# A change to a kernel

A Trainium2 kernel in Tile. Each change is traced through the code before it is run; then its result is given, and at the end why.

## The inputs

From the reference program:

~~~python
kernel_name = 'mk_macaron_d1_jaxref_r8_235b13'
~~~

The reference program's inputs, by name, type and shape:

~~~text
L0_attn_x: float32 [8, 512, 128]
L0_attn_Wq: float32 [128, 1024]
L0_attn_Wk: float32 [128, 1024]
L0_attn_Wv: float32 [128, 1024]
L0_attn_Wproj: float32 [1024, 128]
L0_attn_q_rms_w: float32 [64]
L0_attn_k_rms_w: float32 [64]
L0_attn_omega: float32 [16]
L0_attn_u: float32 [16, 64]
L0_ffn_W1: float32 [512, 128]
L0_ffn_b1: float32 [512]
L0_ffn_W2: float32 [128, 512]
L0_ffn_b2: float32 [128]
L0_ffn_scale: float32 []
~~~

## The kernel

This version passes the check below.

~~~python
from contextlib import ExitStack
import concourse.bass as bass
import concourse.tile as tile
from concourse import mybir
from concourse.masks import make_identity
from concourse._compat import with_exitstack
F32 = mybir.dt.float32
F32R = mybir.dt.float32r
F16 = mybir.dt.float16
AF = mybir.ActivationFunctionType
ALU = mybir.AluOpType
AX = mybir.AxisListType
PSUM = bass.MemoryType.PSUM
@with_exitstack
def kernel_body(
    ctx: ExitStack,
    tc: tile.TileContext,
    x: bass.AP,
    wq: bass.AP,
    wk: bass.AP,
    wv: bass.AP,
    wproj: bass.AP,
    q_rms_w: bass.AP,
    k_rms_w: bass.AP,
    omega: bass.AP,
    u: bass.AP,
    w1: bass.AP,
    b1: bass.AP,
    w2: bass.AP,
    b2: bass.AP,
    scale: bass.AP,
    out: bass.AP,
):
    nc = tc.nc
    B, T, C = x.shape
    H, D = u.shape
    P = 128
    NT = T // P
    HG = 4
    NG = H // HG
    GW = HG * D
    HID = w1.shape[0]
    NHC = HID // P
    EPS = 1e-5
    AUG = 256.0
    GMAX = 255.0
    const = ctx.enter_context(tc.tile_pool(name="const", bufs=1))
    ident = const.tile([P, P], F32, name="ident")
    make_identity(nc, ident)
    nhalf = const.tile([P, 8], F32, name="nhalf")
    nc.vector.memset(nhalf, -0.5)
    phalf = const.tile([P, H], F32, name="phalf")
    nc.vector.memset(phalf, 0.5)
    xr = const.tile([P, B * NT, C], F32, name="xr")
    for b in range(B):
        nc.sync.dma_start(
            xr[:, b * NT : (b + 1) * NT, :],
            x[b].rearrange("(t p) c -> p t c", p=P),
        )
    def layernorm(pool, b):
        mv = pool.tile([P, NT, 2], F32, name="mv")
        for t in range(NT):
            st = pool.tile([P, 6], F32, name="st")
            nc.vector.bn_stats(st, xr[:, b * NT + t, :])
            nc.vector.bn_aggr(mv[:, t, :], st)
        rstd = pool.tile([P, NT], F32, name="rstd")
        nc.gpsimd.tensor_scalar(rstd, mv[:, :, 1], EPS, None, ALU.add)
        nc.gpsimd.tensor_tensor(rstd, rstd, nhalf[:, :NT], ALU.pow)
        xn = pool.tile([P, NT, C], F32, name="xn")
        for t in range(NT):
            nc.vector.tensor_scalar(
                xn[:, t, :], xr[:, b * NT + t, :], mv[:, t, 0:1], rstd[:, t : t + 1],
                ALU.subtract, ALU.mult,
            )
        return xn
    def transpose_split(pool, ps_pool, ps_tag, xn):
        pt = ps_pool.tile([P, NT, P], F32, tag=ps_tag, name="pt")
        for t in range(NT):
            nc.tensor.transpose(pt[:, t, :], xn[:, t, :], ident)
        ptf = pt.rearrange("p t c -> p (t c)")
        hi = pool.tile([P, T], F32R, name="xh")
        lo = pool.tile([P, T], F32R, name="xl")
        nc.scalar.copy(hi, ptf)
        nc.vector.tensor_tensor(lo, ptf, hi.bitcast(F32), ALU.subtract)
        return hi, lo
    def mm3(o, sh, sl, mh, ml, start=True, stop=True):
        nc.tensor.matmul(o, sh, mh, start=start, stop=False)
        nc.tensor.matmul(o, sh, ml, start=False, stop=False)
        nc.tensor.matmul(o, sl, mh, start=False, stop=stop)
    def residual(pool, ps_pool, ps_tag, b, ot):
        pt = ps_pool.tile([P, NT, P], F32, tag=ps_tag, name="pr")
        for t in range(NT):
            nc.tensor.transpose(pt[:, t, :], ot[:, t * P : (t + 1) * P], ident)
        nc.vector.tensor_tensor(
            xr[:, b * NT : (b + 1) * NT, :], pt, xr[:, b * NT : (b + 1) * NT, :], ALU.add
        )
    w1t = const.tile([P, HID], F32, name="w1t")
    w2t = const.tile([P, HID], F32, name="w2t")
    b1c = const.tile([P, NHC], F32, name="b1c")
    b2h = const.tile([P, 1], F32, name="b2h")
    scl = const.tile([P, 1], F32, name="scl")
    emask = const.tile([4, 4, P], F32, name="emask")
    with tc.tile_pool(name="wload", bufs=1) as wl, tc.tile_pool(
        name="wps", bufs=2, space=PSUM
    ) as wps:
        w1s = wl.tile([P, NHC, C], F32, name="w1s")
        nc.sync.dma_start(w1s, w1.rearrange("(k p) c -> p k c", p=P))
        w2s = wl.tile([P, HID], F32, name="w2s")
        nc.sync.dma_start(w2s, w2)
        with nc.allow_non_contiguous_dma(reason="bias columns"):
            nc.gpsimd.dma_start(b1c, b1.rearrange("(k p) -> p k", p=P))
            nc.gpsimd.dma_start(b2h, b2.rearrange("(p o) -> p o", o=1))
        nc.gpsimd.dma_start(scl, scale.partition_broadcast(P))
        nc.vector.tensor_scalar(b2h, b2h, 0.5, None, ALU.mult)
        pw1 = wps.tile([P, HID], F32, name="pw")
        for k in range(NHC):
            nc.tensor.transpose(pw1[:, k * P : (k + 1) * P], w1s[:, k, :], ident)
        nc.scalar.copy(w1t, pw1)
        pw2 = wps.tile([P, HID], F32, name="pw")
        for k in range(NHC):
            nc.tensor.transpose(
                pw2[:, k * P : (k + 1) * P], w2s[:, k * P : (k + 1) * P], ident
            )
        nc.scalar.copy(w2t, pw2)
    nc.gpsimd.memset(emask, 1.0)
    nc.gpsimd.affine_select(
        emask, emask, pattern=[[1, 4], [0, P]], base=0, channel_multiplier=-1,
        compare_op=ALU.is_equal, fill=0.0,
    )
    wqkh = const.tile([P, NG, 2, GW], F32R, name="wqkh")
    wqkl = const.tile([P, NG, 2, GW], F32R, name="wqkl")
    GV = GW + HG
    wvh = const.tile([P, NG, GV], F32R, name="wvh")
    wvl = const.tile([P, NG, GV], F32R, name="wvl")
    wph = const.tile([P, H // 2, C], F32R, name="wph")
    wpl = const.tile([P, H // 2, C], F32R, name="wpl")
    kw = const.tile([P, D], F32, name="kw")
    om = const.tile([P, H], F32, name="om")
    def attn_weights():
        with tc.tile_pool(name="aload", bufs=1) as wl:
            for n, src in ((0, wq), (1, wk)):
                s = wl.tile([P, NG, GW], F32, tag="ws", name="ws", bufs=2)
                nc.sync.dma_start(s, src.rearrange("c (g n) -> c g n", g=NG))
                nc.scalar.copy(wqkh[:, :, n, :], s)
                nc.vector.tensor_tensor(
                    wqkl[:, :, n, :], s, wqkh[:, :, n, :].bitcast(F32), ALU.subtract
                )
                if n == 1:
                    ub = wl.tile([P, H, D], F32, name="ub")
                    nc.gpsimd.dma_start(ub, u.partition_broadcast(P))
                    wqb = wl.tile([P, D], F32, name="wqb")
                    wkb = wl.tile([P, D], F32, name="wkb")
                    nc.gpsimd.dma_start(wqb, q_rms_w.partition_broadcast(P))
                    nc.gpsimd.dma_start(wkb, k_rms_w.partition_broadcast(P))
                    nc.vector.scalar_tensor_tensor(kw, wqb, 0.125, wkb, ALU.mult, ALU.mult)
                    usq = wl.tile([P, H, D], F32, name="usq")
                    nc.scalar.activation(usq, ub, AF.Square)
                    un = wl.tile([P, H], F32, name="un")
                    nc.vector.tensor_reduce(un, usq, AX.X, ALU.add)
                    nc.gpsimd.tensor_tensor(un, un, phalf, ALU.pow)
                    nc.gpsimd.tensor_scalar(un, un, 1e-6, None, ALU.max)
                    ur = wl.tile([P, H], F32, name="ur")
                    nc.vector.reciprocal(ur, un)
                    nc.vector.tensor_scalar(ur, ur, 0.125, None, ALU.mult)
                    nc.vector.tensor_tensor(
                        ub, ub, ur[:, :, None].to_broadcast([P, H, D]), ALU.mult
                    )
                    nc.vector.tensor_tensor(
                        ub, ub, wkb[:, None, :].to_broadcast([P, H, D]), ALU.mult
                    )
                    sv = s.rearrange("p g (h d) -> p (g h) d", d=D)
                    nc.vector.tensor_tensor(ub, ub, sv, ALU.mult)
                    gc = wl.tile([P, H], F32, name="gc")
                    nc.vector.tensor_reduce(gc, ub, AX.X, ALU.add)
                    gcv = gc.rearrange("p (g h) -> p g h", h=HG)
                    nc.vector.tensor_copy(wvh[:, :, GW:], gcv)
                    nc.vector.tensor_tensor(
                        wvl[:, :, GW:], gcv, wvh[:, :, GW:].bitcast(F32), ALU.subtract
                    )
            s = wl.tile([P, NG, GW], F32, tag="ws", name="ws", bufs=2)
            nc.sync.dma_start(s, wv.rearrange("c (g n) -> c g n", g=NG))
            nc.scalar.copy(wvh[:, :, :GW], s)
            nc.vector.tensor_tensor(
                wvl[:, :, :GW], s, wvh[:, :, :GW].bitcast(F32), ALU.subtract
            )
            sp = wl.tile([P, H // 2, C], F32, tag="ws", name="ws", bufs=2)
            nc.sync.dma_start(sp, wproj.rearrange("(k p) c -> p k c", p=P))
            nc.scalar.copy(wph, sp)
            nc.vector.tensor_tensor(wpl, sp, wph.bitcast(F32), ALU.subtract)
            ob = wl.tile([P, H], F32, name="ob")
            nc.gpsimd.dma_start(ob, omega.partition_broadcast(P))
            oa = wl.tile([P, H], F32, name="oa")
            nc.vector.scalar_tensor_tensor(oa, ob, -1.0, ob, ALU.mult, ALU.min)
            nc.scalar.activation(oa, oa, AF.Exp)
            nc.scalar.activation(oa, oa, AF.Ln, bias=1.0)
            nc.vector.scalar_tensor_tensor(om, ob, 0.0, oa, ALU.max, ALU.add)
            for h in range(H):
                nc.gpsimd.tensor_scalar(
                    om[:, h : h + 1], om[:, h : h + 1], 2.0 ** (-0.5 * (h + 1)), None, ALU.mult
                )
    def ffn_phase(last):
        with ExitStack() as c2:
            pool = c2.enter_context(tc.tile_pool(name="ffn", bufs=2))
            ps = c2.enter_context(tc.tile_pool(name="fps", bufs=2, space=PSUM))
            for b in range(B):
                xn = layernorm(pool, b)
                lt = pool.tile([4, 4, C], F32, name="lt")
                for n, r0 in enumerate((1, 2, 9, 10)):
                    nc.sync.dma_start(lt[:, n, :], xn[r0 : r0 + 7 : 2, 0, :])
                e1 = pool.tile([4, 4, P], F32, name="e1")
                nc.gpsimd.tensor_tensor(
                    e1, lt[:, 0:1, :].to_broadcast([4, 4, P]), emask, ALU.mult
                )
                e2 = pool.tile([4, 4, 4, 32], F32, name="e2")
                nc.gpsimd.tensor_tensor(
                    e2,
                    lt[:, 2, :].rearrange("q (r c) -> q c r", c=4)[:, :, None, :]
                    .to_broadcast([4, 4, 4, 32]),
                    emask[:, :, 0:32][:, None, :, :].to_broadcast([4, 4, 4, 32]),
                    ALU.mult,
                )
                eff = []
                for n, (ee, wt) in enumerate(
                    ((e1.rearrange("q a b -> q (a b)"), w1t),
                     (e2.rearrange("q a b c -> q (a b c)"), w2t))
                ):
                    pe = ps.tile([P, HID], F32, tag="lora", name="pe")
                    nc.tensor.matmul(pe, lt[:, 1 + 2 * n, :], ee, start=True, stop=True)
                    we = pool.tile([P, HID], F32, name=f"we{n}")
                    nc.vector.scalar_tensor_tensor(we, pe, scl, wt, ALU.mult, ALU.add)
                    weh = pool.tile([P, HID], F32R, name=f"weh{n}")
                    wel = pool.tile([P, HID], F32R, name=f"wel{n}")
                    nc.scalar.copy(weh, we)
                    nc.gpsimd.tensor_tensor(wel, we, weh.bitcast(F32), ALU.subtract)
                    eff.append((weh, wel))
                (w1h, w1l), (w2h, w2l) = eff
                xh, xl = transpose_split(pool, ps, "tp", xn)
                po = ps.tile([P, T], F32, tag="po", name="po")
                gs = []
                for k in range(NHC):
                    ph = ps.tile([P, T], F32, tag="ph", name="ph")
                    ks = slice(k * P, (k + 1) * P)
                    mm3(ph, w1h[:, ks], w1l[:, ks], xh, xl)
                    g = pool.tile([P, T], F32, name="g")
                    nc.scalar.activation(g, ph, AF.Gelu, bias=b1c[:, k : k + 1])
                    gh = pool.tile([P, T], F32R, name="gh", bufs=4)
                    gl = pool.tile([P, T], F32R, name="gl", bufs=4)
                    nc.vector.tensor_copy(gh, g)
                    nc.vector.tensor_tensor(gl, g, gh.bitcast(F32), ALU.subtract)
                    gs.append((gh, gl))
                for k in range(NHC):
                    ks = slice(k * P, (k + 1) * P)
                    gh, gl = gs[k]
                    mm3(po, w2h[:, ks], w2l[:, ks], gh, gl, start=(k == 0), stop=(k == NHC - 1))
                ot = pool.tile([P, T], F32, name="ot")
                nc.scalar.activation(ot, po, AF.Identity, bias=b2h, scale=0.5)
                residual(pool, ps, "tp", b, ot)
                if last:
                    nc.sync.dma_start(
                        out[b].rearrange("(t p) c -> p t c", p=P),
                        xr[:, b * NT : (b + 1) * NT, :],
                    )
    def attention_phase():
        with ExitStack() as c2:
            keep = c2.enter_context(tc.tile_pool(name="akeep", bufs=1))
            pool = c2.enter_context(tc.tile_pool(name="attn", bufs=2))
            psq = c2.enter_context(tc.tile_pool(name="psq", bufs=2, space=PSUM))
            pss = c2.enter_context(tc.tile_pool(name="pss", bufs=3, space=PSUM))
            psa = c2.enter_context(tc.tile_pool(name="psa", bufs=1, space=PSUM))
            psm = c2.enter_context(tc.tile_pool(name="psm", bufs=1, space=PSUM))
            psp = c2.enter_context(tc.tile_pool(name="psp", bufs=1, space=PSUM))
            NS = 2 * HG
            W1 = NS * 2 * D
            TW = 2 * W1
            flat = keep.tile([P, NT * (TW + 2)], F16, name="flat")
            nc.vector.memset(flat, 0.0)
            buf = flat[:, : NT * TW].rearrange("p (t x) -> p t x", t=NT)
            reg2 = buf[:, :, W1:].rearrange("p t (n s d) -> p t n s d", n=NS, s=2)
            aug, hi2 = reg2[:, :, :, 0, :], reg2[:, :, :, 1, :]
            def lo1(t):
                pitch = W1 // 2 + D
                w = buf[:, t, : 2 * pitch].rearrange("p (a x) -> p a x", a=2)
                w = w[:, :, : W1 // 2].rearrange("p a (n x) -> p a n x", n=HG)
                return w[:, :, :, :D]
            def hi1(t):
                w = buf[:, t, D : D + W1].rearrange("p (a x) -> p a x", a=2)
                w = w.rearrange("p a (n x) -> p a n x", n=HG)
                q, k = w[:, 0, :, :D], buf[:, t, W1 // 2 : W1].rearrange(
                    "p (n x) -> p n x", n=HG
                )[:, :, :D]
                return q, k
            diag = flat.rearrange("p (t x) -> p t x", t=NT)[:, :, W1 + HG * 2 * D : TW]
            diag = diag.rearrange("p t (n s) -> p t n s", n=HG)
            irow = keep.tile([P, NT, NT], F32, name="irow")
            nc.gpsimd.iota(
                irow, pattern=[[P, NT], [-P, NT]], base=0, channel_multiplier=1,
                allow_small_or_imprecise_dtypes=True,
            )
            prow = keep.tile([P, 1], F32, name="prow")
            nc.gpsimd.iota(
                prow, pattern=[[0, 1]], base=0, channel_multiplier=1,
                allow_small_or_imprecise_dtypes=True,
            )
            for n in range(HG):
                for half in range(2):
                    nc.vector.tensor_scalar(
                        aug[:, :, n, half : 2 * NT : 2], irow, 0.0, 1.0 / AUG,
                        ALU.max, ALU.mult,
                    )
                nc.vector.memset(aug[:, :, n, 2 * NT : 2 * NT + 2], 1.0)
            SB = 16
            NM = P // SB - 1
            m0 = 2 * NT + 2
            vm = keep.tile([P, 3, NM], F32, name="vm")
            nc.gpsimd.iota(
                vm[:, 0, :], pattern=[[-SB, NM]], base=-SB, channel_multiplier=1,
                allow_small_or_imprecise_dtypes=True,
            )
            nc.vector.tensor_scalar(vm[:, 1, :], vm[:, 0, :], 0.0, -30000.0, ALU.is_ge, ALU.mult)
            nc.vector.tensor_scalar(vm[:, 2, :], vm[:, 0, :], float(SB), None, ALU.is_lt)
            nc.vector.tensor_tensor(vm[:, 2, :], vm[:, 2, :], vm[:, 1, :], ALU.mult)
            nc.vector.tensor_scalar(vm[:, 1, :], vm[:, 0, :], 0.0, None, ALU.is_lt)
            for t in range(NT):
                for a in range(2):
                    nc.vector.tensor_copy(
                        aug[:, t, a * HG : (a + 1) * HG, m0 + t * NM : m0 + (t + 1) * NM],
                        vm[:, 1 + a, :][:, None, :].to_broadcast([P, HG, NM]),
                    )
            rall = keep.tile([P, B * H, NT], F32, name="rall")
            gall = keep.tile([P, B * NG, NT, HG], F32, name="gall")
            tc.keep_in_program_order(
                nc.scalar.preload_act_table_set("natural_log_exp_and_others")
            )
            xhl = {}
            st = {}
            pj = {}
            def prep(b, g):
                if g == 0:
                    xn = layernorm(pool, b)
                    xhl[b] = transpose_split(pool, psm, "m", xn)
                xh, xl = xhl[b]
                stk = pool.tile([P, NT, 2 * NS, P], F16, name="stk")
                v = pool.tile([P, NT, HG, D + 1], F32, name="v")
                nc.gpsimd.memset(v[:, :, :, D : D + 1], 1.0)
                lg = pool.tile([P, NT, HG], F32, name="lg")
                qks = []
                for t in range(NT):
                    tsl = slice(t * P, (t + 1) * P)
                    pq = psq.tile([P, NS, D], F32, tag="q", name="pq")
                    mm3(
                        pq.rearrange("p n d -> p (n d)"), xh[:, tsl], xl[:, tsl],
                        wqkh[:, g].rearrange("p a n -> p (a n)"),
                        wqkl[:, g].rearrange("p a n -> p (a n)"),
                    )
                    pv = psq.tile([P, GV], F32, tag="q", name="pv")
                    mm3(pv, xh[:, tsl], xl[:, tsl], wvh[:, g], wvl[:, g])
                    sq = pool.tile([P, NS, D], F32, name="sq")
                    nc.scalar.activation(sq, pq, AF.Square, scale=0.125)
                    ss = pool.tile([P, NS], F32, name="ss")
                    nc.vector.tensor_reduce(ss, sq, AX.X, ALU.add)
                    r = pool.tile([P, NS], F32, name="r")
                    nc.gpsimd.tensor_scalar(r, ss, EPS, None, ALU.add)
                    nc.gpsimd.tensor_tensor(r, r, nhalf[:, :NS], ALU.pow)
                    qk = pool.tile([P, NS, D], F32, name="qk")
                    nc.vector.tensor_tensor(
                        qk, pq, r[:, :, None].to_broadcast([P, NS, D]), ALU.mult
                    )
                    nc.gpsimd.tensor_tensor(
                        qk[:, HG:, :], qk[:, HG:, :],
                        kw[:, None, :].to_broadcast([P, HG, D]), ALU.mult,
                    )
                    h2 = hi2[:, t]
                    nc.scalar.copy(h2, qk)
                    hv = h2.rearrange("p (a n) d -> p a n d", a=2)
                    nc.vector.tensor_tensor(
                        lo1(t), qk.rearrange("p (a n) d -> p a n d", a=2), hv, ALU.subtract
                    )
                    for a, o in enumerate(hi1(t)):
                        nc.vector.tensor_copy(o, hv[:, a])
                    nc.scalar.copy(
                        v[:, t, :, :D], pv[:, :GW].rearrange("p (h d) -> p h d", d=D)
                    )
                    nc.vector.tensor_tensor(lg[:, t, :], pv[:, GW:], r[:, HG:], ALU.mult)
                la = pool.tile([P, NT, HG], F32, name="la")
                nc.vector.scalar_tensor_tensor(la, lg, -1.0, lg, ALU.mult, ALU.min)
                nc.scalar.activation(la, la, AF.Exp)
                nc.scalar.activation(la, la, AF.Ln, bias=1.0)
                nc.vector.scalar_tensor_tensor(la, lg, 0.0, la, ALU.max, ALU.add)
                ga = gall[:, b * NG + g]
                nc.gpsimd.tensor_tensor(
                    ga, la,
                    om[:, g * HG : (g + 1) * HG][:, None, :].to_broadcast([P, NT, HG]),
                    ALU.mult,
                )
                gm = pool.tile([P, NT, HG], F32, name="gm")
                nc.gpsimd.tensor_scalar(gm, ga, GMAX, -AUG, ALU.min, ALU.mult)
                nc.gpsimd.tensor_copy(diag[:, :, :, 0], gm)
                nc.gpsimd.tensor_tensor(diag[:, :, :, 1], gm, diag[:, :, :, 0], ALU.subtract)
                pg = pool.tile([P, NT, HG], F32, name="pg")
                nc.gpsimd.tensor_scalar(pg, gm, prow, -1.0 / AUG, ALU.mult, ALU.mult)
                ko = aug[:, :, HG:, :]
                nc.gpsimd.tensor_copy(ko[:, :, :, 2 * NT], pg)
                nc.gpsimd.tensor_tensor(
                    ko[:, :, :, 2 * NT + 1], pg, ko[:, :, :, 2 * NT], ALU.subtract
                )
                for t in range(NT):
                    nc.sync.dma_start_transpose(stk[:, t], buf[:, t, :])
                st[(b, g)] = (stk, v)
            def attend(b, g):
                stk, v = st.pop((b, g))
                def score(o, h, c):
                    for i in range(2):
                        nc.tensor.matmul(
                            o, stk[:, c, i * NS + HG + h, :], stk[:, c:, i * NS + h, :],
                            start=(i == 0), stop=(i == 1),
                        )
                for pr in range(HG // 2):
                    hA, hB = 2 * pr, 2 * pr + 1
                    units = [
                        ((hA, 0, 0),),
                        ((hA, 1, 0), (hA, 3, 3)),
                        ((hA, 2, 0), (hB, 2, 2)),
                        ((hB, 0, 0),),
                        ((hB, 1, 0), (hB, 3, 3)),
                    ]
                    loc = {}
                    for un in units:
                        sc = pss.tile([P, NT, P], F32, tag="s", name="sc")
                        pt = pool.tile([P, NT, P], F32, name="prob", bufs=8)
                        for h, c, o in un:
                            score(sc[:, o : o + NT - c, :], h, c)
                            loc[(h, c)] = (pt, o)
                        nc.scalar.activation(pt, sc, AF.Exp)
                        if len(un) == 1:
                            dg = pt[:, 0, :]
                            pat = [[1, P]]
                        else:
                            dg = pt[:, 0 : un[1][2] + 1 : un[1][2], :]
                            pat = [[0, 2], [1, P]]
                        nc.gpsimd.affine_select(
                            dg, dg, pattern=pat, base=0, channel_multiplier=-1,
                            compare_op=ALU.is_ge, fill=0.0,
                        )
                    yn = pool.tile([P, NT, 2, D], F32, name="yn")
                    for hh in range(2):
                        h = 2 * pr + hh
                        av = psa.tile([P, NT, D + 1], F32, tag="a", name="av")
                        for t in range(NT):
                            for c in range(t + 1):
                                pt, o = loc[(h, c)]
                                nc.tensor.matmul(
                                    av[:, t, :], pt[:, o + t - c, :], v[:, c, h, :],
                                    start=(c == 0), stop=(c == t),
                                )
                        rr = rall[:, b * H + g * HG + h, :]
                        nc.vector.reciprocal(rr, av[:, :, D])
                        nc.vector.tensor_tensor(
                            yn[:, :, hh, :], av[:, :, :D],
                            rr[:, :, None].to_broadcast([P, NT, D]), ALU.mult,
                        )
                    py = psm.tile([P, NT, P], F32, tag="m", name="py")
                    for t in range(NT):
                        nc.tensor.transpose(
                            py[:, t, :], yn[:, t].rearrange("p a d -> p (a d)"), ident
                        )
                    pyf = py.rearrange("p t c -> p (t c)")
                    yh = pool.tile([P, T], F32R, name="yh")
                    yl = pool.tile([P, T], F32R, name="yl")
                    nc.scalar.copy(yh, pyf)
                    nc.vector.tensor_tensor(yl, pyf, yh.bitcast(F32), ALU.subtract)
                    k = g * (HG // 2) + pr
                    if k == 0:
                        pj[b] = psp.tile([P, T], F32, tag="j", name="pj")
                    mm3(pj[b], wph[:, k, :], wpl[:, k, :], yh, yl,
                        start=(k == 0), stop=(k == H // 2 - 1))
                if g == NG - 1:
                    ot = pool.tile([P, T], F32, name="ot")
                    nc.scalar.copy(ot, pj.pop(b))
                    residual(pool, psm, "m", b, ot)
            us = [(b, g) for b in range(B) for g in range(NG)]
            prep(*us[0])
            for n, un in enumerate(us):
                if n + 1 < len(us):
                    prep(*us[n + 1])
                attend(*un)
    ffn_phase(False)
    attn_weights()
    attention_phase()
    ffn_phase(True)
_INS = [
    "L0_attn_x", "L0_attn_Wq", "L0_attn_Wk", "L0_attn_Wv", "L0_attn_Wproj",
    "L0_attn_q_rms_w", "L0_attn_k_rms_w", "L0_attn_omega", "L0_attn_u",
    "L0_ffn_W1", "L0_ffn_b1", "L0_ffn_W2", "L0_ffn_b2", "L0_ffn_scale",
]
_OUTS = [((8, 512, 128), "float32")]
def kernel(**inputs):
    import numpy as _np
    import concourse.bacc as _bacc
    import concourse.tile as _tile
    from concourse import mybir as _mybir
    from concourse.bass_utils import run_bass_kernel_spmd as _run
    nc = _bacc.Bacc("TRN2", target_bir_lowering=False, num_devices=1)
    arrays, args = {}, []
    for name in _INS:
        a = _np.ascontiguousarray(inputs[name])
        if a.ndim == 0:
            a = a.reshape(1)
        arrays[f"in_{name}_dram"] = a
        args.append(
            nc.dram_tensor(
                f"in_{name}_dram", a.shape, _mybir.dt.from_np(a.dtype), kind="ExternalInput"
            ).ap()
        )
    for i, (shape, dtype) in enumerate(_OUTS):
        dt = _mybir.dt.from_np(_np.dtype(dtype))
        args.append(nc.dram_tensor(f"out_{i}_dram", shape, dt, kind="ExternalOutput").ap())
    with _tile.TileContext(nc) as tc:
        kernel_body(tc, *args)
    r = _run(nc, [arrays], core_ids=[0])
    got = tuple(r.results[0][f"out_{i}_dram"] for i in range(len(_OUTS)))
    return got[0]
~~~

## The check

Each version is built for the chip and then run in the instruction-level simulator with its race detector on. The run must end, and the outputs must be finite and agree with the reference within bounds. A version can fail by a data race, a semaphore race, a deadlock, NaN or inf, wrong values, a read of memory that it has not written, or a refusal by the build. The simulator fills memory that was never written with NaN and refuses most reads of bytes that still belong to an earlier tile. Tile gives a tile its slot at its first write; tiles of one tag take their slots in the order in which the code first writes them, while other ready work may be reordered; a deadlock over slots is found when the kernel is built.

## Change 1, to the kernel above

~~~diff
--- before.py
+++ after.py
@@ -265,32 +265,39 @@
             keep = c2.enter_context(tc.tile_pool(name="akeep", bufs=1))
             pool = c2.enter_context(tc.tile_pool(name="attn", bufs=2))
             psq = c2.enter_context(tc.tile_pool(name="psq", bufs=2, space=PSUM))
-            pss = c2.enter_context(tc.tile_pool(name="pss", bufs=3, space=PSUM))
-            psa = c2.enter_context(tc.tile_pool(name="psa", bufs=1, space=PSUM))
+            pss = c2.enter_context(tc.tile_pool(name="pss", bufs=2, space=PSUM))
+            psa = c2.enter_context(tc.tile_pool(name="psa", bufs=2, space=PSUM))
             psm = c2.enter_context(tc.tile_pool(name="psm", bufs=1, space=PSUM))
             psp = c2.enter_context(tc.tile_pool(name="psp", bufs=1, space=PSUM))
             NS = 2 * HG
             W1 = NS * 2 * D
             TW = 2 * W1
-            flat = keep.tile([P, NT * (TW + 2)], F16, name="flat")
-            nc.vector.memset(flat, 0.0)
-            buf = flat[:, : NT * TW].rearrange("p (t x) -> p t x", t=NT)
-            reg2 = buf[:, :, W1:].rearrange("p t (n s d) -> p t n s d", n=NS, s=2)
-            aug, hi2 = reg2[:, :, :, 0, :], reg2[:, :, :, 1, :]
-            def lo1(t):
-                pitch = W1 // 2 + D
-                w = buf[:, t, : 2 * pitch].rearrange("p (a x) -> p a x", a=2)
-                w = w[:, :, : W1 // 2].rearrange("p a (n x) -> p a n x", n=HG)
-                return w[:, :, :, :D]
-            def hi1(t):
-                w = buf[:, t, D : D + W1].rearrange("p (a x) -> p a x", a=2)
-                w = w.rearrange("p a (n x) -> p a n x", n=HG)
-                q, k = w[:, 0, :, :D], buf[:, t, W1 // 2 : W1].rearrange(
-                    "p (n x) -> p n x", n=HG
-                )[:, :, :D]
-                return q, k
-            diag = flat.rearrange("p (t x) -> p t x", t=NT)[:, :, W1 + HG * 2 * D : TW]
-            diag = diag.rearrange("p t (n s) -> p t n s", n=HG)
+            NF = 2
+            m0 = 2 * NT + 2
+            SB = 16
+            NM = P // SB - 1
+            class Stack:
+                def __init__(self, n):
+                    flat = keep.tile([P, NT * (TW + 2)], F16, name=f"flat{n}")
+                    nc.vector.memset(flat, 0.0)
+                    self.buf = flat[:, : NT * TW].rearrange("p (t x) -> p t x", t=NT)
+                    reg2 = self.buf[:, :, W1:].rearrange(
+                        "p t (n s d) -> p t n s d", n=NS, s=2
+                    )
+                    self.aug, self.hi2 = reg2[:, :, :, 0, :], reg2[:, :, :, 1, :]
+                    diag = flat.rearrange("p (t x) -> p t x", t=NT)
+                    self.diag = diag[:, :, W1 + HG * 2 * D : TW].rearrange(
+                        "p t (n s) -> p t n s", n=HG
+                    )
+                def lo1(self, t):
+                    pitch = W1 // 2 + D
+                    w = self.buf[:, t, : 2 * pitch].rearrange("p (a x) -> p a x", a=2)
+                    w = w[:, :, : W1 // 2].rearrange("p a (n x) -> p a n x", n=HG)
+                    return w[:, :, :, :D]
+                def hi1(self, t):
+                    q = self.buf[:, t, : W1 // 2].rearrange("p (n x) -> p n x", n=HG)
+                    k = self.buf[:, t, W1 // 2 : W1].rearrange("p (n x) -> p n x", n=HG)
+                    return q[:, :, D:], k[:, :, :D]
             irow = keep.tile([P, NT, NT], F32, name="irow")
             nc.gpsimd.iota(
                 irow, pattern=[[P, NT], [-P, NT]], base=0, channel_multiplier=1,
@@ -301,16 +308,6 @@
                 prow, pattern=[[0, 1]], base=0, channel_multiplier=1,
                 allow_small_or_imprecise_dtypes=True,
             )
-            for n in range(HG):
-                for half in range(2):
-                    nc.vector.tensor_scalar(
-                        aug[:, :, n, half : 2 * NT : 2], irow, 0.0, 1.0 / AUG,
-                        ALU.max, ALU.mult,
-                    )
-                nc.vector.memset(aug[:, :, n, 2 * NT : 2 * NT + 2], 1.0)
-            SB = 16
-            NM = P // SB - 1
-            m0 = 2 * NT + 2
             vm = keep.tile([P, 3, NM], F32, name="vm")
             nc.gpsimd.iota(
                 vm[:, 0, :], pattern=[[-SB, NM]], base=-SB, channel_multiplier=1,
@@ -320,169 +317,246 @@
             nc.vector.tensor_scalar(vm[:, 2, :], vm[:, 0, :], float(SB), None, ALU.is_lt)
             nc.vector.tensor_tensor(vm[:, 2, :], vm[:, 2, :], vm[:, 1, :], ALU.mult)
             nc.vector.tensor_scalar(vm[:, 1, :], vm[:, 0, :], 0.0, None, ALU.is_lt)
-            for t in range(NT):
-                for a in range(2):
-                    nc.vector.tensor_copy(
-                        aug[:, t, a * HG : (a + 1) * HG, m0 + t * NM : m0 + (t + 1) * NM],
-                        vm[:, 1 + a, :][:, None, :].to_broadcast([P, HG, NM]),
-                    )
+            stacks = []
+            for f in range(NF):
+                sk = Stack(f)
+                stacks.append(sk)
+                for n in range(HG):
+                    for half in range(2):
+                        nc.vector.tensor_scalar(
+                            sk.aug[:, :, n, half : 2 * NT : 2], irow, 0.0, 1.0 / AUG,
+                            ALU.max, ALU.mult,
+                        )
+                    nc.vector.memset(sk.aug[:, :, n, 2 * NT : 2 * NT + 2], 1.0)
+                for t in range(NT):
+                    for a in range(2):
+                        nc.vector.tensor_copy(
+                            sk.aug[:, t, a * HG : (a + 1) * HG, m0 + t * NM : m0 + (t + 1) * NM],
+                            vm[:, 1 + a, :][:, None, :].to_broadcast([P, HG, NM]),
+                        )
             rall = keep.tile([P, B * H, NT], F32, name="rall")
             gall = keep.tile([P, B * NG, NT, HG], F32, name="gall")
             tc.keep_in_program_order(
                 nc.scalar.preload_act_table_set("natural_log_exp_and_others")
             )
+            plan = []
+            def at(slot, order, fn, *args):
+                plan.append((slot, order, len(plan), fn, args))
             xhl = {}
-            st = {}
+            U = {}
             pj = {}
-            def prep(b, g):
-                if g == 0:
-                    xn = layernorm(pool, b)
-                    xhl[b] = transpose_split(pool, psm, "m", xn)
+            def ln_a(b):
+                xhl[b] = layernorm(pool, b)
+            def ln_b(b):
+                xhl[b] = transpose_split(pool, psm, "m", xhl[b])
+            def prep_pq(n, b, g, t):
+                if t == 0:
+                    U[n] = dict(
+                        stk=pool.tile([P, NT, 2 * NS, P], F16, name="stk"),
+                        v=pool.tile([P, NT, HG, D + 1], F32, name="v", bufs=3),
+                        lg=pool.tile([P, NT, HG], F32, name="lg", bufs=3),
+                    )
+                    nc.gpsimd.memset(U[n]["v"][:, :, :, D : D + 1], 1.0)
                 xh, xl = xhl[b]
-                stk = pool.tile([P, NT, 2 * NS, P], F16, name="stk")
-                v = pool.tile([P, NT, HG, D + 1], F32, name="v")
-                nc.gpsimd.memset(v[:, :, :, D : D + 1], 1.0)
-                lg = pool.tile([P, NT, HG], F32, name="lg")
-                qks = []
-                for t in range(NT):
-                    tsl = slice(t * P, (t + 1) * P)
-                    pq = psq.tile([P, NS, D], F32, tag="q", name="pq")
-                    mm3(
-                        pq.rearrange("p n d -> p (n d)"), xh[:, tsl], xl[:, tsl],
-                        wqkh[:, g].rearrange("p a n -> p (a n)"),
-                        wqkl[:, g].rearrange("p a n -> p (a n)"),
-                    )
-                    pv = psq.tile([P, GV], F32, tag="q", name="pv")
-                    mm3(pv, xh[:, tsl], xl[:, tsl], wvh[:, g], wvl[:, g])
-                    sq = pool.tile([P, NS, D], F32, name="sq")
-                    nc.scalar.activation(sq, pq, AF.Square, scale=0.125)
-                    ss = pool.tile([P, NS], F32, name="ss")
-                    nc.vector.tensor_reduce(ss, sq, AX.X, ALU.add)
-                    r = pool.tile([P, NS], F32, name="r")
-                    nc.gpsimd.tensor_scalar(r, ss, EPS, None, ALU.add)
-                    nc.gpsimd.tensor_tensor(r, r, nhalf[:, :NS], ALU.pow)
-                    qk = pool.tile([P, NS, D], F32, name="qk")
-                    nc.vector.tensor_tensor(
-                        qk, pq, r[:, :, None].to_broadcast([P, NS, D]), ALU.mult
-                    )
-                    nc.gpsimd.tensor_tensor(
-                        qk[:, HG:, :], qk[:, HG:, :],
-                        kw[:, None, :].to_broadcast([P, HG, D]), ALU.mult,
-                    )
-                    h2 = hi2[:, t]
-                    nc.scalar.copy(h2, qk)
-                    hv = h2.rearrange("p (a n) d -> p a n d", a=2)
-                    nc.vector.tensor_tensor(
-                        lo1(t), qk.rearrange("p (a n) d -> p a n d", a=2), hv, ALU.subtract
-                    )
-                    for a, o in enumerate(hi1(t)):
-                        nc.vector.tensor_copy(o, hv[:, a])
-                    nc.scalar.copy(
-                        v[:, t, :, :D], pv[:, :GW].rearrange("p (h d) -> p h d", d=D)
-                    )
-                    nc.vector.tensor_tensor(lg[:, t, :], pv[:, GW:], r[:, HG:], ALU.mult)
+                tsl = slice(t * P, (t + 1) * P)
+                pq = psq.tile([P, NS, D], F32, tag="q", name="pq")
+                mm3(
+                    pq.rearrange("p n d -> p (n d)"), xh[:, tsl], xl[:, tsl],
+                    wqkh[:, g].rearrange("p a n -> p (a n)"),
+                    wqkl[:, g].rearrange("p a n -> p (a n)"),
+                )
+                sq = pool.tile([P, NS, D], F32, name="sq")
+                nc.scalar.activation(sq, pq, AF.Square, scale=0.125)
+                ss = pool.tile([P, NS], F32, name="ss")
+                nc.vector.tensor_reduce(ss, sq, AX.X, ALU.add)
+                nc.vector.tensor_scalar(ss, ss, EPS, None, ALU.add)
+                r = pool.tile([P, NS], F32, name="r", bufs=3)
+                nc.gpsimd.tensor_tensor(r, ss, nhalf[:, :NS], ALU.pow)
+                U[n][t] = (pq, r)
+            def prep_pv(n, b, g, t):
+                xh, xl = xhl[b]
+                tsl = slice(t * P, (t + 1) * P)
+                pv = psm.tile([P, GV], F32, tag="m", name="pv")
+                mm3(pv, xh[:, tsl], xl[:, tsl], wvh[:, g], wvl[:, g])
+                nc.scalar.copy(
+                    U[n]["v"][:, t, :, :D], pv[:, :GW].rearrange("p (h d) -> p h d", d=D)
+                )
+                nc.vector.tensor_tensor(
+                    U[n]["lg"][:, t, :], pv[:, GW:], U[n][t][1][:, HG:], ALU.mult
+                )
+            def prep_qk(n, t):
+                pq, r = U[n][t]
+                qk = pool.tile([P, NS, D], F32, name="qk")
+                nc.vector.tensor_tensor(
+                    qk, pq, r[:, :, None].to_broadcast([P, NS, D]), ALU.mult
+                )
+                nc.gpsimd.tensor_tensor(
+                    qk[:, HG:, :], qk[:, HG:, :],
+                    kw[:, None, :].to_broadcast([P, HG, D]), ALU.mult,
+                )
+                U[n][t] = qk
+            def prep_split(n, t):
+                qk = U[n].pop(t)
+                sk = stacks[n % NF]
+                h2 = sk.hi2[:, t]
+                nc.scalar.copy(h2, qk)
+                hv = h2.rearrange("p (a n) d -> p a n d", a=2)
+                nc.vector.tensor_tensor(
+                    sk.lo1(t), qk.rearrange("p (a n) d -> p a n d", a=2), hv, ALU.subtract
+                )
+                for a, o in enumerate(sk.hi1(t)):
+                    nc.vector.tensor_copy(o, hv[:, a])
+            def gate_a(n):
+                lg = U[n]["lg"]
                 la = pool.tile([P, NT, HG], F32, name="la")
                 nc.vector.scalar_tensor_tensor(la, lg, -1.0, lg, ALU.mult, ALU.min)
                 nc.scalar.activation(la, la, AF.Exp)
                 nc.scalar.activation(la, la, AF.Ln, bias=1.0)
+                U[n]["la"] = la
+            def gate_b(n, b, g):
+                lg, la = U[n]["lg"], U[n]["la"]
+                sk = stacks[n % NF]
                 nc.vector.scalar_tensor_tensor(la, lg, 0.0, la, ALU.max, ALU.add)
                 ga = gall[:, b * NG + g]
-                nc.gpsimd.tensor_tensor(
+                nc.vector.tensor_tensor(
                     ga, la,
                     om[:, g * HG : (g + 1) * HG][:, None, :].to_broadcast([P, NT, HG]),
                     ALU.mult,
                 )
                 gm = pool.tile([P, NT, HG], F32, name="gm")
-                nc.gpsimd.tensor_scalar(gm, ga, GMAX, -AUG, ALU.min, ALU.mult)
-                nc.gpsimd.tensor_copy(diag[:, :, :, 0], gm)
-                nc.gpsimd.tensor_tensor(diag[:, :, :, 1], gm, diag[:, :, :, 0], ALU.subtract)
+                nc.vector.tensor_scalar(gm, ga, GMAX, -AUG, ALU.min, ALU.mult)
                 pg = pool.tile([P, NT, HG], F32, name="pg")
-                nc.gpsimd.tensor_scalar(pg, gm, prow, -1.0 / AUG, ALU.mult, ALU.mult)
-                ko = aug[:, :, HG:, :]
-                nc.gpsimd.tensor_copy(ko[:, :, :, 2 * NT], pg)
-                nc.gpsimd.tensor_tensor(
+                nc.vector.tensor_scalar(pg, gm, prow, -1.0 / AUG, ALU.mult, ALU.mult)
+                ko = sk.aug[:, :, HG:, :]
+                nc.vector.tensor_copy(sk.diag[:, :, :, 0], gm)
+                nc.vector.tensor_copy(ko[:, :, :, 2 * NT], pg)
+                nc.vector.tensor_tensor(
+                    sk.diag[:, :, :, 1], gm, sk.diag[:, :, :, 0], ALU.subtract
+                )
+                nc.vector.tensor_tensor(
                     ko[:, :, :, 2 * NT + 1], pg, ko[:, :, :, 2 * NT], ALU.subtract
                 )
-                for t in range(NT):
-                    nc.sync.dma_start_transpose(stk[:, t], buf[:, t, :])
-                st[(b, g)] = (stk, v)
-            def attend(b, g):
-                stk, v = st.pop((b, g))
-                def score(o, h, c):
+            def trans(n, t):
+                nc.sync.dma_start_transpose(U[n]["stk"][:, t], stacks[n % NF].buf[:, t, :])
+            def units(pr):
+                hA, hB = 2 * pr, 2 * pr + 1
+                return [
+                    ((hA, 0, 0),),
+                    ((hA, 1, 0), (hA, 3, 3)),
+                    ((hA, 2, 0), (hB, 2, 2)),
+                    ((hB, 0, 0),),
+                    ((hB, 1, 0), (hB, 3, 3)),
+                ]
+            def score(n, pr, j):
+                stk = U[n]["stk"]
+                un = units(pr)[j]
+                sc = pss.tile([P, NT, P], F32, tag="s", name="sc")
+                pt = pool.tile([P, NT, P], F32, name="prob", bufs=5)
+                for h, c, o in un:
                     for i in range(2):
                         nc.tensor.matmul(
-                            o, stk[:, c, i * NS + HG + h, :], stk[:, c:, i * NS + h, :],
-                            start=(i == 0), stop=(i == 1),
+                            sc[:, o : o + NT - c, :], stk[:, c, i * NS + HG + h, :],
+                            stk[:, c:, i * NS + h, :], start=(i == 0), stop=(i == 1),
                         )
+                nc.scalar.activation(pt, sc, AF.Exp)
+                if len(un) == 1:
+                    dg = pt[:, 0, :]
+                    pat = [[1, P]]
+                else:
+                    dg = pt[:, 0 : un[1][2] + 1 : un[1][2], :]
+                    pat = [[0, 2], [1, P]]
+                nc.gpsimd.affine_select(
+                    dg, dg, pattern=pat, base=0, channel_multiplier=-1,
+                    compare_op=ALU.is_ge, fill=0.0,
+                )
+                U[n][("p", pr, j)] = pt
+            last = {0: 0, 1: 1, 2: 2, 3: 1}
+            def weigh(n, pr, j):
+                pt = U[n].pop(("p", pr, j))
+                v = U[n]["v"]
+                for h, c, o in units(pr)[j]:
+                    if c == 0:
+                        U[n][("av", h)] = psa.tile([P, NT, D + 1], F32, tag="a", name="av")
+                    av = U[n][("av", h)]
+                    for t in range(c, NT):
+                        first = c == 0
+                        lastc = c == (t if t < 2 else (2 if t == 2 else LASTC3[h % 2]))
+                        nc.tensor.matmul(
+                            av[:, t, :], pt[:, o + t - c, :], v[:, c, h, :],
+                            start=first, stop=lastc, skip_group_check=True,
+                        )
+            LASTC3 = {0: 2, 1: 3}
+            def norm(n, b, g, h):
+                av = U[n].pop(("av", h))
+                if h % 2 == 0:
+                    U[n]["yn"] = pool.tile([P, NT, 2, D], F32, name="yn")
+                rr = rall[:, b * H + g * HG + h, :]
+                nc.vector.reciprocal(rr, av[:, :, D])
+                nc.vector.tensor_tensor(
+                    U[n]["yn"][:, :, h % 2, :], av[:, :, :D],
+                    rr[:, :, None].to_broadcast([P, NT, D]), ALU.mult,
+                )
+            def ytr(n):
+                yn = U[n]["yn"]
+                py = psm.tile([P, NT, P], F32, tag="m", name="py")
+                for t in range(NT):
+                    nc.tensor.transpose(
+                        py[:, t, :], yn[:, t].rearrange("p a d -> p (a d)"), ident
+                    )
+                pyf = py.rearrange("p t c -> p (t c)")
+                yh = pool.tile([P, T], F32R, name="yh")
+                yl = pool.tile([P, T], F32R, name="yl")
+                nc.scalar.copy(yh, pyf)
+                nc.vector.tensor_tensor(yl, pyf, yh.bitcast(F32), ALU.subtract)
+                U[n]["y"] = (yh, yl)
+            def proj(n, b, g, pr):
+                yh, yl = U[n]["y"]
+                k = g * (HG // 2) + pr
+                if k == 0:
+                    pj[b] = psp.tile([P, T], F32, tag="j", name="pj")
+                mm3(pj[b], wph[:, k, :], wpl[:, k, :], yh, yl,
+                    start=(k == 0), stop=(k == H // 2 - 1))
+            def out_a(b):
+                ot = pool.tile([P, T], F32, name="ot")
+                nc.scalar.copy(ot, pj.pop(b))
+                pj[b] = ot
+            def out_b(b):
+                residual(pool, psm, "m", b, pj.pop(b))
+            us = [(b, g) for b in range(B) for g in range(NG)]
+            S = 10
+            LEAD = 20
+            LAG = 2
+            for n, (b, g) in enumerate(us):
+                s0 = n * S
+                p0 = s0 - LEAD
+                if g == 0:
+                    at(p0 - 4, 5, ln_a, b)
+                    at(p0 - 2, 5, ln_b, b)
+                for t in range(NT):
+                    pt = p0 + (5 * t) // 2
+                    at(pt, 3, prep_pq, n, b, g, t)
+                    at(pt + 2, 3.2, prep_pv, n, b, g, t)
+                    at(pt + 2, 3.1, prep_qk, n, t)
+                    at(pt + 3, 3.3, prep_split, n, t)
+                at(p0 + 10, 4, gate_a, n)
+                at(p0 + 11, 4, gate_b, n, b, g)
+                for t in range(NT):
+                    at(p0 + 11, 5, trans, n, t)
                 for pr in range(HG // 2):
-                    hA, hB = 2 * pr, 2 * pr + 1
-                    units = [
-                        ((hA, 0, 0),),
-                        ((hA, 1, 0), (hA, 3, 3)),
-                        ((hA, 2, 0), (hB, 2, 2)),
-                        ((hB, 0, 0),),
-                        ((hB, 1, 0), (hB, 3, 3)),
-                    ]
-                    loc = {}
-                    for un in units:
-                        sc = pss.tile([P, NT, P], F32, tag="s", name="sc")
-                        pt = pool.tile([P, NT, P], F32, name="prob", bufs=8)
-                        for h, c, o in un:
-                            score(sc[:, o : o + NT - c, :], h, c)
-                            loc[(h, c)] = (pt, o)
-                        nc.scalar.activation(pt, sc, AF.Exp)
-                        if len(un) == 1:
-                            dg = pt[:, 0, :]
-                            pat = [[1, P]]
-                        else:
-                            dg = pt[:, 0 : un[1][2] + 1 : un[1][2], :]
-                            pat = [[0, 2], [1, P]]
-                        nc.gpsimd.affine_select(
-                            dg, dg, pattern=pat, base=0, channel_multiplier=-1,
-                            compare_op=ALU.is_ge, fill=0.0,
-                        )
-                    yn = pool.tile([P, NT, 2, D], F32, name="yn")
-                    for hh in range(2):
-                        h = 2 * pr + hh
-                        av = psa.tile([P, NT, D + 1], F32, tag="a", name="av")
-                        for t in range(NT):
-                            for c in range(t + 1):
-                                pt, o = loc[(h, c)]
-                                nc.tensor.matmul(
-                                    av[:, t, :], pt[:, o + t - c, :], v[:, c, h, :],
-                                    start=(c == 0), stop=(c == t),
-                                )
-                        rr = rall[:, b * H + g * HG + h, :]
-                        nc.vector.reciprocal(rr, av[:, :, D])
-                        nc.vector.tensor_tensor(
-                            yn[:, :, hh, :], av[:, :, :D],
-                            rr[:, :, None].to_broadcast([P, NT, D]), ALU.mult,
-                        )
-                    py = psm.tile([P, NT, P], F32, tag="m", name="py")
-                    for t in range(NT):
-                        nc.tensor.transpose(
-                            py[:, t, :], yn[:, t].rearrange("p a d -> p (a d)"), ident
-                        )
-                    pyf = py.rearrange("p t c -> p (t c)")
-                    yh = pool.tile([P, T], F32R, name="yh")
-                    yl = pool.tile([P, T], F32R, name="yl")
-                    nc.scalar.copy(yh, pyf)
-                    nc.vector.tensor_tensor(yl, pyf, yh.bitcast(F32), ALU.subtract)
-                    k = g * (HG // 2) + pr
-                    if k == 0:
-                        pj[b] = psp.tile([P, T], F32, tag="j", name="pj")
-                    mm3(pj[b], wph[:, k, :], wpl[:, k, :], yh, yl,
-                        start=(k == 0), stop=(k == H // 2 - 1))
+                    for j in range(5):
+                        k = s0 + 5 * pr + j
+                        at(k, 1, score, n, pr, j)
+                        at(k + LAG, 2, weigh, n, pr, j)
+                    at(s0 + 5 * pr + 2 + LAG, 2.5, norm, n, b, g, 2 * pr)
+                    at(s0 + 5 * pr + 4 + LAG, 2.5, norm, n, b, g, 2 * pr + 1)
+                    at(s0 + 5 * pr + 5 + LAG, 2.6, ytr, n)
+                    at(s0 + 5 * pr + 6 + LAG, 2.7, proj, n, b, g, pr)
                 if g == NG - 1:
-                    ot = pool.tile([P, T], F32, name="ot")
-                    nc.scalar.copy(ot, pj.pop(b))
-                    residual(pool, psm, "m", b, ot)
-            us = [(b, g) for b in range(B) for g in range(NG)]
-            prep(*us[0])
-            for n, un in enumerate(us):
-                if n + 1 < len(us):
-                    prep(*us[n + 1])
-                attend(*un)
+                    at(s0 + 2 * 5 + 2 + LAG, 0, out_a, b)
+                    at(s0 + 2 * 5 + 3 + LAG, 2.8, out_b, b)
+            with tc.manual_schedule():
+                for _, _, _, fn, args in sorted(plan, key=lambda e: e[:3]):
+                    fn(*args)
     ffn_phase(False)
     attn_weights()
     attention_phase()
~~~

### Trace

1. The diff, hunk by hunk.
- PSUM pools: `pss` goes from 3 to 2 bufs and `psa` from 1 to 2.
- `flat`, `buf`, `aug`, `hi2`, `diag`, `lo1` and `hi1` move into class `Stack`, built twice (`NF = 2`) as `flat0` and `flat1`. `m0`, `SB` and `NM` move up.
- The `aug` constants are written per stack in a loop over `stacks`.
- `prep` and `attend` become `ln_a`, `ln_b`, `prep_pq`, `prep_pv`, `prep_qk`, `prep_split`, `gate_a`, `gate_b`, `trans`, `score`, `weigh`, `norm`, `ytr`, `proj`, `out_a` and `out_b`. All but `ln_a`, `ln_b`, `out_a` and `out_b` share dict `U[n]`.
- `pv` moves from `psq` tag "q" to `psm` tag "m". `v`, `lg` and `r` get 3 bufs, and `prob` goes from 8 to 5.
- Several gpsimd operations move to the vector engine.
- `at(slot, order, fn, *args)` fills `plan`, which is sorted and run under `tc.manual_schedule()`.

2. PSUM budget. `wproj` is viewed as `(k p) c` with k = H // 2, so H*D = 64*H and D = 64. `pq` is 8*64*4 = 2048 bytes, one bank. `pv` is 260*4 = 1040 bytes and `av` is 4*65*4 = 1040 bytes, one bank each. The sum is psq 2 + pss 2 + psa 2 + psm 1 + psp 1 = 8 banks, exactly the 8 that the Trainium skill's PSUM page gives. This closes.

3. SBUF growth. One `flat` is 4*2050*2 = 16400 bytes. The second `flat` adds 16400 and the third `v` adds 4160, while three `prob` slots give back 6144. The slopes `2.0 ** (-0.5 * (h + 1))` suggest H = 16. On that assumption const is near 56 KB and the old attention pools near 116 KB, so the new total is about 187 KB against about 208 KiB (212992 bytes). The margin is over 20 KB.

4. Stack geometry. Is the new `hi1` the same set of bytes?
- Old q: base D, four blocks of 128, first 64, giving 64 + 128n to 128 + 128n. New q: `q[:, :, D:]` of blocks of 128 gives the same range.
- k is 512 + 128n for 64 in both versions.
- `lo1` is unchanged: pitch 576, ending at 576 + 384 + 64 = 1024.
- `diag` has pitch 2050 and lands at aug column 2t of head HG + n. It stays inside `flat`.
- Every other byte has the `memset(flat, 0.0)`.
This closes.

5. Plan order for n = 0. s0 = 0 and p0 = -20. `ln_a` runs at -24 and `ln_b` at -22, so `xhl[0]` holds the (xh, xl) pair before `prep_pq` at slot -20. `prep_pq` sets up `U[0]` and ends with `U[n][t] = (pq, r)`, so `U[0][0]` is a tuple. `prep_pq` for t = 1, at -18, writes `U[0][1]`.

6. Slot -18 then holds, for t = 0, `at(pt + 2, 3.2, prep_pv, ...)` and `at(pt + 2, 3.1, prep_qk, ...)`. The sort key is `e[:3]`, that is slot, order, index. Hence 3.1 runs before 3.2, whatever the order of the `at` calls, and `prep_qk(0, 0)` runs first.

7. `prep_qk` reads `pq, r = U[n][t]`, computes, and ends with `U[n][t] = qk`. The tuple is gone. `prep_pv(0, 0, 0, 0)` then evaluates `U[n][t][1][:, HG:]`. Does this still name `r`? It does not: `U[0][0]` is the tile `qk` of [128, 8, 64]. Its `[1]` takes partition 1, not the second tuple item.

8. The shape of that operand. If an integer index drops its dimension, `qk[1]` is [8, 64] and `[:, 4:]` gives [8, 60]. If it keeps the dimension, the result is [1, 4, 64]. The other operands are `U[n]["lg"][:, t, :]` at [128, 4] and `pv[:, GW:]` at [128, 4]. Neither reading matches a `tensor_tensor` over 128 partitions by 4 elements. An operand shape check in the builder would stop here, though that check is not among the printed lines.

9. Does a later fault hold even without a shape check? `score` at slots 0 to 4 appends `("p", 0, j)`, and `weigh` runs at slots 2 to 6 for j = 0 to 4 in that order.
- j = 0 is `((0, 0, 0),)`. c == 0, so `U[0][("av", 0)]` is made.
- j = 1 is `((0, 1, 0), (0, 3, 3))`. Head 0 exists.
- j = 2 is `((hA, 2, 0), (hB, 2, 2))`. Head 0 exists. For head 1, c = 2, so `if c == 0` is false and `av = U[n][("av", h)]` reads key `("av", 1)`.

10. Who writes `("av", 1)`? Only `weigh` with h = 1 and c = 0, which is unit j = 3 `((hB, 0, 0),)` at slot 5. Unit j = 2 runs at slot 4. No other line sets the key, so this is a Python KeyError while the kernel is being built. It needs no assumption about the builder's checks.

11. The start flags share that cause. Head hB is met in the order c = 2, 0, 1, 3, while `first = c == 0`. Even with a tile present, the c = 0 matmul would restart t = 2 and t = 3 and lose the c = 2 contribution. For hA the order is 0, 1, 3, 2, and `LASTC3[0] = 2` fits it. There, `start` on each t clears bits over the whole bank, and the Trainium skill's PSUM page says a later matmul without `first_mm` then overwrites instead of adding. With c = 0 issued for t = 0, 1, 2, 3 first, the c = 1 matmul at t = 1 would find its bit cleared by the starts of t = 2 and 3, and its partial sum would be overwritten. These are wrong-value faults that tracing never reaches.

12. Remaining places. `gate_b` at p0 + 11 follows `gate_a` at p0 + 10, and `trans` at order 5 follows `gate_b` at order 4. The last `proj` at s0 + 13 precedes `out_a` at s0 + 14. Those dict entries are present. Slot deadlocks are judged only after tracing, which does not complete.

13. Ranking. The first fault met is the `prep_pv` operand taken from the overwritten `U[n][t]`, a shape mismatch at plan slot -18. Behind it stands the missing `("av", 1)` key at slot 4, certain on every schedule because it is raised in plain Python. Both stop construction before any simulation, so the wrong accumulation of step 11 never shows. The forecast is a failure at the build.

Verdict before the run: the build refuses it (chance of passing: 2 in 100).

### Result

The version was refused by the build.

~~~text
AssertionError: tensor_tensor partition size mismatch: AP[0] has 128 partitions, AP[2] has 8 partitions
  line 592, in kernel: kernel_body(tc, *args)
  line 562, in kernel_body: attention_phase()
  line 559, in attention_phase: fn(*args)
  line 384, in prep_pv: nc.vector.tensor_tensor(
~~~

## Trying a fix

Step 7 found it: AP[0] is `lg` with 128 partitions, AP[2] is `qk[1]` with 8. `qk` needs its own key, which leaves `r` readable. Steps 10 and 11 name the next faults: `av` needs creation and one bank start at first use, with stops matching that order.

~~~diff
--- before.py
+++ after.py
@@ -357,5 +357,4 @@
                         lg=pool.tile([P, NT, HG], F32, name="lg", bufs=3),
                     )
-                    nc.gpsimd.memset(U[n]["v"][:, :, :, D : D + 1], 1.0)
                 xh, xl = xhl[b]
                 tsl = slice(t * P, (t + 1) * P)
@@ -377,4 +376,6 @@
                 xh, xl = xhl[b]
                 tsl = slice(t * P, (t + 1) * P)
+                if t == 0:
+                    nc.gpsimd.memset(U[n]["v"][:, :, :, D : D + 1], 1.0)
                 pv = psm.tile([P, GV], F32, tag="m", name="pv")
                 mm3(pv, xh[:, tsl], xl[:, tsl], wvh[:, g], wvl[:, g])
@@ -395,7 +396,7 @@
                     kw[:, None, :].to_broadcast([P, HG, D]), ALU.mult,
                 )
-                U[n][t] = qk
+                U[n][("qk", t)] = qk
             def prep_split(n, t):
-                qk = U[n].pop(t)
+                qk = U[n].pop(("qk", t))
                 sk = stacks[n % NF]
                 h2 = sk.hi2[:, t]
@@ -476,15 +477,16 @@
                 v = U[n]["v"]
                 for h, c, o in units(pr)[j]:
-                    if c == 0:
+                    fresh = ("av", h) not in U[n]
+                    if fresh:
                         U[n][("av", h)] = psa.tile([P, NT, D + 1], F32, tag="a", name="av")
                     av = U[n][("av", h)]
                     for t in range(c, NT):
-                        first = c == 0
-                        lastc = c == (t if t < 2 else (2 if t == 2 else LASTC3[h % 2]))
+                        first = fresh and t == c
+                        lastc = c == LASTC[h % 2][t]
                         nc.tensor.matmul(
                             av[:, t, :], pt[:, o + t - c, :], v[:, c, h, :],
                             start=first, stop=lastc, skip_group_check=True,
                         )
-            LASTC3 = {0: 2, 1: 3}
+            LASTC = {0: (0, 1, 2, 2), 1: (0, 1, 1, 3)}
             def norm(n, b, g, h):
                 av = U[n].pop(("av", h))
~~~

The operand becomes `r[:, HG:]`, 128 by 4. Each `av` bank gets one start, so later columns overwrite once and then add. The old `v` memset of unit n+3 fell at s0+10, before unit n's last `weigh` at s0+11; moved, it falls at s0+12, so three slots suffice. At most two `av` tiles live at once. The unprinted rules of `manual_schedule`, and how the simulator treats the single start, remain the main risks. Chance of passing: 82 in 100.

The patched version passed the check.

The run confirms the patch as a whole: build, race detector and values pass, in the simulator and not on a chip. It cures the fault, because `lg` again gets the factors of `r`, and its lines add no explicit wait. Only the ones column of `v` is written two slots later. The forecast did not know the rules of `manual_schedule`. No run tested the `av`, `LASTC` or memset hunks alone. The printed code still shows that creation of `av` at first use is needed, because the old `weigh` reads a missing key at unit j = 2. That the new stops and the moved memset are needed is not proven.

## Why change 1 failed

The deciding rule comes from the message: the operands of `tensor_tensor` must agree in partition size. `prep_qk` at order 3.1 replaced the tuple in `U[n][t]` with `qk`, and `prep_pv` at order 3.2 then took row 1 of that tile for `r`. In the first kernel `r` was a local variable of `prep`, and nothing rebound it between its computation and the `lg` multiply of the same `t`.

For the accumulation the Trainium skill's page on PSUM gives the rule: `first_mm` clears the bits of the whole bank in the quadrants written. In the first kernel each column group of `av` finished before the next one started, so those clears did no harm.

On a chip. The build refuses this version, so no program exists and nothing reaches a chip.

The trace in hindsight. Steps 6 to 8 decided it: the sort order, the overwritten entry, and the operand shape.

Step 8 left open whether the integer index keeps its dimension and whether a shape check exists. The message settles both: the dimension is dropped and the builder asserts.

Step 3 rested on a guess of H = 16. The patched version was built and passed, so the space did suffice, but the total itself was not shown.

The missing `("av", 1)` key of steps 9 and 10 and the bit clearing of step 11 never showed in a run. The patched version lacks both, with creation at first use and one start per `av` tile.

To carry over. When one function is split into planned stages that share a dictionary, sort the stages by their real key and check that none overwrites an entry that a later stage still reads under the same name.
